# A change to a kernel

A Trainium2 kernel in Tile for eight cores. Each change is traced through the code before it is run; then its result is given, and at the end why.

## The inputs

From the reference program:

~~~python
kernel_name = 'mk_xattn_ffn_d1_seqx_r4_429465'
~~~

The reference program's inputs, by name, type and shape, before any split over the cores:

~~~text
x: bfloat16 [32, 256, 256]
ctx_1024: bfloat16 [32, 256, 256]
L0_xattn_wq: bfloat16 [256, 256]
L0_xattn_bq: bfloat16 [256]
L0_xattn_wk: bfloat16 [256, 256]
L0_xattn_bk: bfloat16 [256]
L0_xattn_wv: bfloat16 [256, 256]
L0_xattn_bv: bfloat16 [256]
L0_xattn_wo: bfloat16 [256, 256]
L0_xattn_bo: bfloat16 [256]
L0_ffn_Wg: bfloat16 [8, 256]
L0_ffn_W1: bfloat16 [8, 512, 256]
L0_ffn_b1: bfloat16 [8, 512]
L0_ffn_A1: bfloat16 [8, 16, 256]
L0_ffn_B1: bfloat16 [8, 512, 16]
L0_ffn_W2: bfloat16 [8, 256, 512]
L0_ffn_b2: bfloat16 [8, 256]
L0_ffn_A2: bfloat16 [8, 16, 512]
L0_ffn_B2: bfloat16 [8, 256, 16]
L0_ffn_W3: bfloat16 [8, 512, 256]
L0_ffn_b3: bfloat16 [8, 512]
L0_ffn_A3: bfloat16 [8, 16, 256]
L0_ffn_B3: bfloat16 [8, 512, 16]
~~~

## The kernel

This version passes the check below. Parts that the changes do not touch are left out, as marked.

~~~python
import numpy as np
import concourse.bass as bass
import concourse.tile as tile
from concourse import mybir
from contextlib import ExitStack
BF = mybir.dt.bfloat16
FP = mybir.dt.float16
F32 = mybir.dt.float32
I32 = mybir.dt.int32
U32 = mybir.dt.uint32
ALU = mybir.AluOpType
ACTF = mybir.ActivationFunctionType
AX = mybir.AxisListType.X
G8 = ("core_a", "core_b", "hbm")
GROUPS = [list(range(8))]
SAFE_BOUND = 70.0
def input_shard_spec():
    spec = {"x": (G8, None, None), "ctx_1024": (G8, None, None)}
    for n in ("W1", "A1", "B1", "W2", "A2", "B2", "W3", "A3", "B3"):
        spec["L0_ffn_" + n] = (G8, None, None)
    for n in ("b1", "b3"):
        spec["L0_ffn_" + n] = (G8, None)
    return spec
def make_consts():
    c = np.zeros((128, 416), np.float32)
    c[:, 0:128] = np.eye(128)
    c[16::32, 128] = 1.0
    for h in range(4):
        c[32 * h:32 * h + 16, 129 + h] = 1.0
        c[32 * h:32 * h + 32, 408 + h] = 1.0
    c[:, 133:261] = np.triu(np.ones((128, 128)), 1)
    c[:, 264:272] = np.arange(8)
    c[0:8, 272:280] = np.triu(np.ones((8, 8)), 1)
    c[0:8, 280:288] = np.triu(np.ones((8, 8)), 0)
    c[:, 288:408] = np.repeat(np.arange(15), 8)
    return c
def kernel(tc, ins, outs):
    nc = tc.nc
    xin, cin = ins["x"], ins["ctx_1024"]
    A = {k[len("L0_xattn_"):]: v for k, v in ins.items() if k.startswith("L0_xattn_")}
    M = {k[len("L0_ffn_"):]: v for k, v in ins.items() if k.startswith("L0_ffn_")}
    out = outs[0]
    NB = 4
    NT = 15
    const_d = nc.inline_tensor(make_consts(), name="const_c")
    es = ExitStack()
    with es:
        cp = es.enter_context(tc.sbuf_pool(name="const", bufs=1))
        wp = es.enter_context(tc.sbuf_pool(name="wall", bufs=1))
        ld_cm = tc.sbuf_pool(name="ld", bufs=1)
        ld = ld_cm.__enter__()
        wqT = cp.tile([128, 2, 16, 32], FP, name="wqT")
        wkT = cp.tile([128, 2, 16, 32], BF, name="wkT")
        va = cp.tile([128, NB, 2, 16, 17], BF, name="va")
        warm = ld.tile([128, 512], BF, name="warm")
        nc.vector.memset(warm[:], 0.0)
        nc.vector.memset(wkT[:], 0.0)
        nc.vector.memset(wqT[:], 0.0)
        nc.vector.memset(va[:, :, :, :, 16:17], 1.0)
        cst = cp.tile([128, 416], F32, name="cst")
        x_sb = cp.tile([128, 8, 256], BF, name="x_sb")
        c_sb = ld.tile([128, 8, 256], BF, name="c_sb")
        wn = {k: ld.tile([128, 2, 256], BF, name="n_" + k) for k in ("wq", "wk", "wv", "wo")}
        xr = xin.rearrange("b (i p) d -> p (b i) d", p=128)
        cr = cin.rearrange("b (i p) d -> p (b i) d", p=128)
        bqc = ld.tile([128, 2], BF, name="bqc")
        nc.sync.dma_start(out=x_sb[:, 0:4, :], in_=xr[:, 0:4, :])
        nc.scalar.dma_start(out=cst[:], in_=const_d[:, :])
        nc.gpsimd.dma_start(out=bqc[:], in_=A["bq"].rearrange("(c p) -> p c", p=128))
        nc.sync.dma_start(out=wn["wk"][:], in_=A["wk"].rearrange("(c p) d -> p c d", p=128))
        nc.scalar.dma_start(out=c_sb[:, 0:4, :], in_=cr[:, 0:4, :])
        nc.sync.dma_start(out=wn["wq"][:], in_=A["wq"].rearrange("(c p) d -> p c d", p=128))
        nc.sync.dma_start(out=wn["wv"][:], in_=A["wv"].rearrange("(c p) d -> p c d", p=128))
        nc.sync.dma_start(out=c_sb[:, 4:8, :], in_=cr[:, 4:8, :])
        nc.sync.dma_start(out=x_sb[:, 4:8, :], in_=xr[:, 4:8, :])
        bvc = cp.tile([128, 2], BF, name="bvc")
        nc.gpsimd.dma_start(out=bvc[:], in_=A["bv"].rearrange("(c p) -> p c", p=128))
        bor = cp.tile([1, 256], BF, name="bor")
        nc.gpsimd.dma_start(out=bor[:], in_=A["bo"].rearrange("(o d) -> o d", o=1))
        wgn = cp.tile([8, 256], BF, name="wgn")
        nc.gpsimd.dma_start(out=wgn[:], in_=M["Wg"][:, :])
        w1n = ld.tile([128, 4, 256], BF, name="w1n")
        w3n = ld.tile([128, 4, 256], BF, name="w3n")
        w2n = ld.tile([128, 2, 512], BF, name="w2n")
        nc.sync.dma_start(out=wn["wo"][:], in_=A["wo"].rearrange("(c p) d -> p c d", p=128))
        nc.sync.dma_start(out=w1n[:], in_=M["W1"].rearrange("e (c p) d -> p (e c) d", p=128))
        nc.sync.dma_start(out=w3n[:], in_=M["W3"].rearrange("e (c p) d -> p (e c) d", p=128))
        nc.sync.dma_start(out=w2n[:], in_=M["W2"].rearrange("e (c p) h -> p (e c) h", p=128))
        bn = {}
        for k, n in (("B1", 4), ("B3", 4), ("B2", 2)):
            bn[k] = ld.tile([128, n, 16], BF, name="n_" + k)
            nc.sync.dma_start(out=bn[k][:], in_=M[k].rearrange("e (c p) r -> p (e c) r", p=128))
        an = {}
        for k in ("A1", "A3"):
            an[k] = ld.tile([16, 256], BF, name="n_" + k)
            nc.sync.dma_start(out=an[k][:], in_=M[k].rearrange("e r d -> (e r) d"))
        an["A2"] = ld.tile([16, 512], BF, name="n_A2")
        nc.sync.dma_start(out=an["A2"][:], in_=M["A2"].rearrange("e r h -> (e r) h"))
        bcol = {}
        for k in ("b1", "b3"):
            bcol[k] = ld.tile([128, 4], BF, name="n_" + k)
            nc.sync.dma_start(out=bcol[k][:], in_=M[k].rearrange("e (c p) -> p (e c)", p=128))
        b2n = cp.tile([8, 256], BF, name="b2n")
        nc.sync.dma_start(out=b2n[:], in_=M["b2"][:, :])
        zd = [tc.dram_tile([NT * 128, 256], FP, name="zd%d" % h) for h in range(2)]
        yd = [tc.dram_tile([NT * 128, 256], BF, name="yd%d" % h) for h in range(2)]
        zero = cp.tile([128, 256], FP, name="zero")
        nc.vector.memset(zero[:], 0.0)
        for h in range(2):
            nc.sync.dma_start(out=zd[h][:].rearrange("(t p) d -> p t d", p=128),
                              in_=zero[:].unsqueeze(1).to_broadcast([128, NT, 256]))
        idf = cst[:, 0:128]
        kaug = cst[:, 128:129]
        hmask = cst[:, 408:412]
        blk = cp.tile([128, 4], BF, name="blk")
        nc.vector.tensor_copy(blk[:], cst[:, 129:133])
        idb = cp.tile([128, 128], BF, name="idb")
        idh = cp.tile([128, 128], FP, name="idh")
        onesr = cp.tile([1, 128], BF, name="onesr")
        neghalf = cp.tile([128, 8], F32, name="neghalf")
        nc.gpsimd.memset(onesr[:], 1.0)
        nc.gpsimd.memset(neghalf[:], -0.5)
        nc.vector.tensor_copy(idh[:], idf)
        nc.vector.tensor_copy(idb[:], idf)
        wvT = cp.tile([128, 2, 256], BF, name="wvT")
        woT = cp.tile([128, 2, 256], BF, name="woT")
        wgT = cp.tile([128, 2, 8], FP, name="wgT")
        bop = cp.tile([128, 256], F32, name="bop")
        wall = wp.tile([128, 8, 3072], FP, name="wall")
        wmine = wp.tile([128, 3072], FP, name="wmine")
        qT = cp.tile([128, NB, 4, 256], FP, name="qT")
        kT = cp.tile([128, NB, 4, 256], FP, name="kT")
        xres = cp.tile([128, 8, 256], F32, name="xres")
        x2 = cp.tile([128, 8, 256], F32, name="x2")
        z = cp.tile([128, 8, 256], FP, name="z")
        gates = cp.tile([128, 8, 8], F32, name="gates")
        wts = cp.tile([128, 8, 2], F32, name="wts")
        pos = cp.tile([128, 8, 2], U32, name="pos")
        triub = cp.tile([128, 128], BF, name="triub")
        onesb = cp.tile([128, 128], BF, name="onesb")
        trib = cp.tile([8, 16], BF, name="trib")
        nc.gpsimd.memset(onesb[:], 1.0)
        nc.vector.tensor_copy(triub[:], cst[:, 133:261])
        nc.vector.tensor_copy(trib[:], cst[0:8, 272:288])
        iota8 = cst[:, 264:272]
        def ln_stats(wk, src, nm):
            st = wk.tile([128, 2, 6], F32, name="st" + nm, tag="st")
            mv = wk.tile([128, 2, 2], F32, name="mv" + nm, tag="mv")
            for i in range(2):
                nc.vector.bn_stats(st[:, i, :], src[:, i, :])
            for i in range(2):
                nc.vector.bn_aggr(mv[:, i, :], st[:, i, :])
            rs = wk.tile([128, 2], F32, name="rs" + nm, tag="rs")
            nc.gpsimd.tensor_scalar(rs[:], mv[:, :, 1], 1e-5, None, ALU.add)
            nc.gpsimd.tensor_tensor(rs[:], rs[:], neghalf[:, 0:2], ALU.pow)
            return mv, rs
        def ln_norm(src, dst, mv, rs):
            for i in range(2):
                nc.vector.tensor_scalar(dst[:, i, :], src[:, i, :], mv[:, i, 0:1], rs[:, i:i + 1], ALU.subtract, ALU.mult)
            nc.vector.memset(dst[:, :, 255:256], 1.0)
        safe = cp.tile([1, 1], I32, name="safe")
        with tc.psum_pool(name="p0", bufs=1) as pp, tc.sbuf_pool(name="s0", bufs=2) as wk, tc.manual_schedule():
            wps = pp.tile([128, 512], F32, name="wps", tag="nq", bufs=1)
            for _ in range(9):
                nc.tensor.matmul(wps[:], lhsT=warm[:, 0:128], rhs=warm[:], start=True, stop=True)
            wqf = ld.tile([128, 2, 256], FP, name="wqf")
            wql = cp.tile([128, 2], F32, name="wql")
            def wtrans(k, dst, src, dt, idn):
                t_ps = pp.tile([128, 2, 256], dt, name="t_ps", tag="t", bufs=2)
                for dc in range(2):
                    for oc in range(2):
                        nc.tensor.transpose(t_ps[:, dc, oc * 128:(oc + 1) * 128], src[:, oc, dc * 128:(dc + 1) * 128], idn[:])
                if k in ("wq", "wk"):
                    for dc in range(2):
                        o_ = dst[:, dc, :, 0:16]
                        i_ = t_ps[:, dc, :].rearrange("p (h r) -> p h r", r=16)
                        if k == "wk":
                            nc.scalar.copy(o_, i_)
                        else:
                            nc.vector.tensor_scalar(o_, i_, 0.25, None, ALU.mult)
                else:
                    nc.vector.tensor_copy(dst[:], t_ps[:])
            xv = [x_sb[:, 2 * b:2 * b + 2, :] for b in range(NB)]
            lns, xns, xnTs, cTs = {}, {}, {}, {}
            def d_stats(b):
                lns[b] = ln_stats(wk, xv[b], "a")
            def d_norm(b):
                xns[b] = wk.tile([128, 2, 256], FP, name="xn")
                ln_norm(xv[b], xns[b], *lns[b])
            def trans_c(b):
                cb = c_sb[:, 2 * b:2 * b + 2, :]
                cTs[b] = wk.tile([128, 2, 256], BF, name="cT")
                t2 = pp.tile([128, 2, 256], BF, name="t2", tag="t", bufs=2)
                for i in range(2):
                    for dc in range(2):
                        nc.tensor.transpose(t2[:, dc, i * 128:(i + 1) * 128], cb[:, i, dc * 128:(dc + 1) * 128], idb[:])
                nc.scalar.copy(cTs[b][:], t2[:])
            def trans_x(b):
                xnTs[b] = wk.tile([128, 2, 256], FP, name="xnT")
                t1 = pp.tile([128, 2, 256], FP, name="t1", tag="t", bufs=2)
                for i in range(2):
                    for dc in range(2):
                        nc.tensor.transpose(t1[:, dc, i * 128:(i + 1) * 128], xns[b][:, i, dc * 128:(dc + 1) * 128], idh[:])
                nc.vector.tensor_copy(xnTs[b][:], t1[:])
            def proj(b, w_, s_, d_):
                for gp in range(2):
                    pj = pp.tile([128, 2, 256], F32, name="pj", tag="pj", bufs=4)
                    for k in range(2):
                        g = gp * 2 + k
                        for dc in range(2):
                            nc.tensor.matmul(pj[:, k, :],
                                             lhsT=w_[:, dc, 4 * g:4 * g + 4, :].rearrange("p h r -> p (h r)"),
                                             rhs=s_[:, dc, :], start=(dc == 0), stop=(dc == 1))
                    if d_ is kT:
                        nc.scalar.activation(d_[:, b, 2 * gp:2 * gp + 2, :], pj[:], ACTF.Identity, bias=kaug)
                    else:
                        nc.scalar.copy(d_[:, b, 2 * gp:2 * gp + 2, :], pj[:])
            def proj_v(b):
                pv = pp.tile([128, 2, 256], F32, name="pv", tag="pj", bufs=4)
                for tt in range(2):
                    for dc in range(2):
                        nc.tensor.matmul(pv[:, tt, :], lhsT=cTs[b][:, dc, tt * 128:(tt + 1) * 128], rhs=wvT[:, dc, :],
                                         start=(dc == 0), stop=(dc == 1))
                nc.vector.tensor_copy(va[:, b, :, :, 0:16], pv[:].rearrange("p t (h r) -> p t h r", r=16))
            nsq = pp.tile([128, 2, NB, 2, 16], F32, name="nsq", tag="nq", bufs=1)
            sqs = {}
            def square(b, j):
                t = (qT, kT)[j]
                sqs[b, j] = wk.tile([128, 4, 256], BF, name="sq%d" % j, bufs=NB)
                (nc.gpsimd if j and b < 2 else nc.vector).tensor_tensor(sqs[b, j][:], t[:, b], t[:, b], ALU.mult)
            def norms(b, j):
                for s in range(2):
                    for g in range(4):
                        nc.tensor.matmul(nsq[:, j, b, s, 4 * g:4 * g + 4], lhsT=sqs[b, j][:, g, s * 128:(s + 1) * 128],
                                         rhs=blk[:], start=True, stop=True)
            bts = {}
            def w_fold(wi, wk_, bk_, ak_):
                wf = wk.tile([128, 4, 256], FP, name="wf%d" % wi, bufs=1)
                lastc = wk.tile([128, 4], F32, name="lc%d" % wi, bufs=1)
                nc.gpsimd.tensor_copy(lastc[:], wk_[:, :, 255])
                for c in range(4):
                    nc.gpsimd.tensor_scalar(wf[:, c, :], wk_[:, c, :], lastc[:, c:c + 1], None, ALU.subtract)
                nc.gpsimd.tensor_copy(wf[:, :, 255], bcol[bk_][:])
                af = wk.tile([16, 256], FP, name="af%d" % wi, bufs=1)
                al = wk.tile([16, 1], F32, name="al%d" % wi, bufs=1)
                nc.gpsimd.tensor_copy(al[:], an[ak_][:, 255:256])
                nc.gpsimd.tensor_scalar(af[:], an[ak_][:], al[:, 0:1], None, ALU.subtract)
                bts[wi] = (wf, af)
            def w_prep(wi, Bk_):
                bt_ps = pp.tile([16, 512], BF, name="btp", tag="t", bufs=2)
                for c in range(4):
                    nc.tensor.transpose(bt_ps[:, c * 128:(c + 1) * 128], bn[Bk_][:, c, :], idb[:])
                bt = wk.tile([16, 512], FP, name="bt%d" % wi, bufs=1)
                nc.vector.tensor_copy(bt[:], bt_ps[:])
                bts[wi] += (bt,)
            def w_acc(wi, dc):
                wf, af, bt = bts[wi]
                acc = pp.tile([128, 512], F32, name="acc", tag="pj", bufs=4)
                nc.tensor.matmul(acc[:], lhsT=af[:, dc * 128:(dc + 1) * 128], rhs=bt[:], start=True, stop=False,
                                 skip_group_check=True)
                for c in range(4):
                    nc.tensor.matmul(acc[:, c * 128:(c + 1) * 128], lhsT=wf[:, c, dc * 128:(dc + 1) * 128],
                                     rhs=idh[:], start=False, stop=(c == 3), skip_group_check=True)
                nc.scalar.copy(wmine[:, wi * 1024 + dc * 512: wi * 1024 + (dc + 1) * 512], acc[:])
            def w2_prep():
                bt_ps = pp.tile([16, 256], BF, name="btp2", tag="t", bufs=2)
                for c in range(2):
                    nc.tensor.transpose(bt_ps[:, c * 128:(c + 1) * 128], bn["B2"][:, c, :], idb[:])
                bt2 = wk.tile([16, 256], BF, name="bt2", bufs=1)
                nc.vector.tensor_copy(bt2[:], bt_ps[:])
                bts[2] = bt2
            def w2_acc(hp):
                bt2 = bts[2]
                acc = pp.tile([128, 512], F32, name="acc2", tag="pj", bufs=4)
                for k in range(2):
                    hc = hp * 2 + k
                    nc.tensor.matmul(acc[:, k * 256:(k + 1) * 256], lhsT=an["A2"][:, hc * 128:(hc + 1) * 128], rhs=bt2[:],
                                     start=(k == 0), stop=False, skip_group_check=True)
                    for dc in range(2):
                        nc.tensor.matmul(acc[:, k * 256 + dc * 128:k * 256 + (dc + 1) * 128],
                                         lhsT=w2n[:, dc, hc * 128:(hc + 1) * 128], rhs=idb[:],
                                         start=False, stop=(k == 1 and dc == 1), skip_group_check=True)
                nc.scalar.copy(wmine[:, 2048 + hp * 512:2048 + (hp + 1) * 512], acc[:])
            d_stats(0)
            nc.vector.tensor_copy(wql[:], wn["wq"][:, :, 255])
            for c in range(2):
                nc.vector.tensor_scalar(wqf[:, c, :], wn["wq"][:, c, :], wql[:, c:c + 1], None, ALU.subtract)
            nc.vector.tensor_copy(wqf[:, :, 255], bqc[:])
            wtrans("wk", wkT, wn["wk"], BF, idb)
            trans_c(0)
            d_stats(1)
            d_norm(0)
            wtrans("wq", wqT, wqf, FP, idh)
            wtrans("wv", wvT, wn["wv"], BF, idb)
            proj(0, wkT, cTs[0], kT)
            for b in range(NB):
# ... lines 297 to 304 left out
                    d_stats(b + 2)
                square(b, 0)
                if b == 1:
                    w_fold(0, w1n, "b1", "A1")
                if b == 2:
                    w_fold(1, w3n, "b3", "A3")
                if b + 1 < NB:
                    proj(b + 1, wkT, cTs[b + 1], kT)
            for b in range(NB):
                norms(b, 0)
                norms(b, 1)
            nm2 = wk.tile([128, 2], F32, name="nm2")
            nc.vector.reduce_max(nm2[:], nsq[:].rearrange("p j b s h -> p j (b s h)"), axis=AX)
            nt_ = pp.tile([1, 2, 128], F32, name="nt_", tag="acc", bufs=1)
            for j in range(2):
                nc.tensor.matmul(nt_[:, j, :], lhsT=nm2[:, j:j + 1], rhs=idf, start=True, stop=True)
            nm1 = wk.tile([1, 2], F32, name="nm1")
            nc.vector.reduce_max(nm1[:], nt_[:], axis=AX)
            bmx = wk.tile([1, 1], F32, name="bmx")
            nc.vector.tensor_tensor(bmx[:], nm1[:, 0:1], nm1[:, 1:2], ALU.mult)
            nc.vector.tensor_scalar(safe[:], bmx[:], SAFE_BOUND * SAFE_BOUND, None, ALU.is_le)
            w_prep(0, "B1")
            w_prep(1, "B3")
            w2_prep()
            for dc in range(2):
                w_acc(0, dc)
            for dc in range(2):
                w_acc(1, dc)
            for hp in range(2):
                w2_acc(hp)
            wtrans("wo", woT, wn["wo"], BF, idb)
            bvr = wk.tile([128, 2, 128], BF, name="bvr", bufs=1)
            nc.vector.tensor_copy(bvr[:], bvc[:].unsqueeze(2).to_broadcast([128, 2, 128]))
            bo_ps = pp.tile([128, 256], F32, name="bo_ps", tag="acc", bufs=1)
            nc.tensor.matmul(bo_ps[:], lhsT=onesr[:], rhs=bor[:], start=True, stop=False)
            for dc in range(2):
                nc.tensor.matmul(bo_ps[:], lhsT=bvr[:, dc, :], rhs=woT[:, dc, :], start=False, stop=(dc == 1))
            nc.vector.tensor_copy(bop[:], bo_ps[:])
            wgf = wk.tile([8, 256], FP, name="wgf", bufs=1)
            wgl = wk.tile([8, 1], F32, name="wgl", bufs=1)
            nc.vector.tensor_copy(wgl[:], wgn[:, 255:256])
            nc.vector.tensor_scalar(wgf[:], wgn[:], wgl[:, 0:1], None, ALU.subtract)
            g_ps = pp.tile([128, 2, 8], FP, name="g_ps", tag="t", bufs=2)
            for dc in range(2):
                nc.tensor.transpose(g_ps[:, dc, :], wgf[:, dc * 128:(dc + 1) * 128], idh[0:8, 0:8])
            nc.vector.tensor_copy(wgT[:], g_ps[:])
        ld_cm.__exit__(None, None, None)
        sv = nc.values_load(safe[0:1, 0:1], min_val=0, max_val=1)
        with tc.If(sv < 1, preferred_fallthrough_block=False):
            with tc.psum_pool(name="pm", bufs=2) as pp, tc.sbuf_pool(name="sm", bufs=2) as wk:
                for b in range(NB):
                    for sc in range(2):
                        m = wk.tile([128, 4, 4], F32, name="m")
                        for g in range(4):
                            s_ps = pp.tile([128, 4, 512], F32, name="ms", bufs=1)
                            for hh in range(4):
                                nc.tensor.matmul(s_ps[:, hh, 0:256],
                                                 lhsT=qT[32 * hh:32 * hh + 32, b, g, sc * 128:(sc + 1) * 128],
                                                 rhs=kT[32 * hh:32 * hh + 32, b, g, :], start=True, stop=True)
                            nc.vector.reduce_max(m[:, g, :], s_ps[:, :, 0:256], axis=AX)
                        mz = wk.tile([128, 4, 4, 32], FP, name="mz")
                        nc.vector.memset(mz[:], 0.0)
                        nc.vector.tensor_scalar(mz[:, :, :, 16], m[:], -1.0, None, ALU.mult)
                        mt = pp.tile([128, 4, 128], FP, name="mt")
                        for g in range(4):
                            nc.tensor.transpose(mt[:, g, :], mz[:, g, :, :].rearrange("p h r -> p (h r)"), idh[:])
                        q_ = qT[:, b, :, sc * 128:(sc + 1) * 128]
                        nc.vector.tensor_tensor(q_, q_, mt[:], ALU.add)
        oh = cp.tile([128, 8, 2, 8], F32, name="oh")
        mask = cp.tile([128, 8, 8], BF, name="mask")
        rks = cp.tile([128, 8, 8], F32, name="rks")
        texp = [cp.tile([1, NT], I32, name="texp%d" % h) for h in range(2)]
        ntot = [cp.tile([1, 1], I32, name="ntot%d" % h) for h in range(2)]
        scat = [[], []]
        SYNC = mybir.DependencyInfo(mybir.DependencyClass.Sync, mybir.DependencyReason.DATA)
# ... lines 380 to 384 left out
        with tc.psum_pool(name="apsum", bufs=1) as pp, tc.sbuf_pool(name="awork", bufs=2) as wk, tc.manual_schedule():
            todo = {}
            winc.append(cc.remote_dma_broadcast_einops(wall[:], wmine[:], remote_sem=wrecv, repeat="R p f -> S p R f"))
            for b in range(NB):
                nc.gpsimd.tensor_tensor(xres[:, 2 * b:2 * b + 2, :], x_sb[:, 2 * b:2 * b + 2, :],
                                        bop[:].unsqueeze(1).to_broadcast([128, 2, 256]), ALU.add)
            def at(u, f, *a):
                todo.setdefault(u, []).append((f, a))
            st_, gTs = {}, {}
            def p_tr(b):
                oT = wk.tile([128, 2, 256], FP, name="oT")
                t3 = pp.tile([128, 2, 256], FP, name="t3", tag="mm", bufs=2)
                for dc in range(2):
                    for i in range(2):
                        nc.tensor.transpose(t3[:, dc, i * 128:(i + 1) * 128], st_[b][:, i, dc * 128:(dc + 1) * 128], idh[:])
                nc.vector.tensor_copy(oT[:], t3[:])
                st_[b] = oT
            def p_out(b):
                oT = st_[b]
                po = pp.tile([128, 2, 256], F32, name="po", tag="mm", bufs=2)
                for sc in range(2):
                    for dc in range(2):
                        nc.tensor.matmul(po[:, sc, :], lhsT=oT[:, dc, sc * 128:(sc + 1) * 128], rhs=woT[:, dc, :],
                                         start=(dc == 0), stop=(dc == 1))
                x2b = x2[:, 2 * b:2 * b + 2, :]
                nc.vector.tensor_tensor(x2b, po[:], xres[:, 2 * b:2 * b + 2, :], ALU.add)
                zb = z[:, 2 * b:2 * b + 2, :]
                ln_norm(x2b, zb, *ln_stats(wk, x2b, "b"))
            def p_zt(b):
                zb = z[:, 2 * b:2 * b + 2, :]
                zT = wk.tile([128, 2, 256], FP, name="zT")
                t4 = pp.tile([128, 2, 256], FP, name="t4", tag="mm", bufs=2)
                for i in range(2):
                    for dc in range(2):
                        nc.tensor.transpose(t4[:, dc, i * 128:(i + 1) * 128], zb[:, i, dc * 128:(dc + 1) * 128], idh[:])
                nc.vector.tensor_copy(zT[:], t4[:])
                st_[b] = zT
            def p_lg(b):
                zT = st_[b]
                lg = pp.tile([128, 2, 8], F32, name="lg", tag="mm", bufs=2)
# ... lines 425 to 428 left out
                l_sb = wk.tile([128, 2, 8], F32, name="l_sb")
                nc.vector.tensor_copy(l_sb[:], lg[:])
                mx = wk.tile([128, 2, 8], F32, name="mx")
                ix = wk.tile([128, 2, 8], U32, name="ix")
# ... lines 433 to 436 left out
                ixf = wk.tile([128, 2, 2], F32, name="ixf")
                nc.vector.tensor_copy(ixf[:], ix[:, :, 0:2])
                ohb = oh[:, 2 * b:2 * b + 2, :, :]
                nc.vector.tensor_tensor(ohb, iota8.unsqueeze(1).unsqueeze(1).to_broadcast([128, 2, 2, 8]),
                                        ixf[:].unsqueeze(3).to_broadcast([128, 2, 2, 8]), ALU.is_equal)
                nc.vector.tensor_tensor(mask[:, 2 * b:2 * b + 2, :], ohb[:, :, 0, :], ohb[:, :, 1, :], ALU.add)
                dd = wk.tile([128, 2], F32, name="dd")
                nc.vector.tensor_tensor(dd[:], mx[:, :, 0], mx[:, :, 1], ALU.subtract)
                st_[b] = dd
            def p_rank(b):
                dd = st_[b]
                rk = pp.tile([128, 2, 8], F32, name="rk", tag="mm", bufs=2)
                q0 = (b // 2) * 4
                for i in range(2):
                    q = 2 * b + i
                    nc.tensor.matmul(rk[:, i, :], lhsT=triub[:], rhs=mask[:, q, :], start=True, stop=(q == q0))
                    for qq in range(q0, q):
                        nc.tensor.matmul(rk[:, i, :], lhsT=onesb[:], rhs=mask[:, qq, :], start=False, stop=(qq == q - 1))
                nc.vector.tensor_copy(rks[:, 2 * b:2 * b + 2, :], rk[:])
                th = wk.tile([128, 2], F32, name="th")
                nc.scalar.activation(th[:], dd[:], ACTF.Tanh, scale=0.5)
                wb = wts[:, 2 * b:2 * b + 2, :]
                nc.vector.tensor_scalar(wb[:, :, 0], th[:], 0.5, 0.5, ALU.mult, ALU.add)
                nc.vector.tensor_scalar(wb[:, :, 1], th[:], -0.5, 0.5, ALU.mult, ALU.add)
                gp = wk.tile([128, 2, 2, 8], F32, name="gp")
                nc.gpsimd.tensor_tensor(gp[:], oh[:, 2 * b:2 * b + 2], wb.unsqueeze(3).to_broadcast([128, 2, 2, 8]), ALU.mult)
                nc.gpsimd.tensor_tensor(gates[:, 2 * b:2 * b + 2, :], gp[:, :, 0, :], gp[:, :, 1, :], ALU.add)
            def p_b2a(b):
                gT_ps = pp.tile([8, 256], F32, name="gT_ps", tag="mm", bufs=2)
                for i in range(2):
                    nc.tensor.transpose(gT_ps[:, i * 128:(i + 1) * 128], gates[:, 2 * b + i, :], idf)
                gTs[b] = wk.tile([8, 256], BF, name="gT")
                nc.vector.tensor_copy(gTs[b][:], gT_ps[:])
            def p_b2b(b):
                b_ps = pp.tile([128, 2, 256], F32, name="b_ps", tag="mm", bufs=2)
                for i in range(2):
                    nc.tensor.matmul(b_ps[:, i, :], lhsT=gTs[b][:, i * 128:(i + 1) * 128], rhs=b2n[:], start=True, stop=True)
                nc.vector.tensor_tensor(x2[:, 2 * b:2 * b + 2, :], x2[:, 2 * b:2 * b + 2, :], b_ps[:], ALU.add)
            def p_cnt(h):
                cn = pp.tile([8, 1], F32, name="cn", tag="mm", bufs=2)
                for q in range(4):
                    nc.tensor.matmul(cn[:], lhsT=mask[:, 4 * h + q, :], rhs=onesb[:, 0:1], start=(q == 0), stop=(q == 3))
                ni = wk.tile([8, 1], I32, name="ni")
                nc.vector.tensor_scalar(ni[:], cn[:], 127.0, None, ALU.add)
                nc.vector.tensor_scalar(ni[:], ni[:], 7, None, ALU.logical_shift_right)
                nb = wk.tile([8, 128], BF, name="nb")
                nc.vector.tensor_copy(nb[:], ni[:].to_broadcast([8, 128]))
                st_["n", h] = nb
            def p_pos(h):
                nb = st_["n", h]
                bs = pp.tile([128, 16], F32, name="bs", tag="mm", bufs=2)
                nc.tensor.matmul(bs[:], lhsT=nb[:], rhs=trib[:], start=True, stop=True)
                bse = wk.tile([128, 16], F32, name="bse")
                nc.vector.tensor_copy(bse[:], bs[:])
                rb = wk.tile([128, 4, 8], F32, name="rb")
                nc.vector.scalar_tensor_tensor(rb[:], bse[:, 0:8].unsqueeze(1).to_broadcast([128, 4, 8]), 128.0,
                                               rks[:, 4 * h:4 * h + 4, :], ALU.mult, ALU.add)
                pr = wk.tile([128, 4, 2, 8], F32, name="pr")
                nc.vector.tensor_tensor(pr[:], oh[:, 4 * h:4 * h + 4], rb[:].unsqueeze(2).to_broadcast([128, 4, 2, 8]), ALU.mult)
                pf = wk.tile([128, 4, 2], F32, name="pf")
                nc.vector.reduce_sum(pf[:], pr[:], axis=AX)
                nc.vector.tensor_copy(pos[:, 4 * h:4 * h + 4, :], pf[:])
                te = wk.tile([1, NT, 8], F32, name="te")
                nc.vector.tensor_tensor(te[:], bse[0:1, 8:16].unsqueeze(1).to_broadcast([1, NT, 8]),
                                        cst[0:1, 288:408].rearrange("p (t e) -> p t e", e=8), ALU.is_le)
                tf = wk.tile([1, NT], F32, name="tf")
                nc.vector.reduce_sum(tf[:], te[:], axis=AX)
                nc.vector.tensor_scalar(texp[h][:], tf[:], 7.0, None, ALU.min)
                nc.vector.tensor_copy(ntot[h][:], bse[0:1, 15:16])
            def p_scat(h, q):
                for k in range(2):
                    ins_ = nc.gpsimd.indirect_dma_start(
                        out=zd[h][:, :], out_offset=bass.IndirectOffsetOnAxis(ap=pos[:, 4 * h + q, k:k + 1], axis=0),
                        in_=z[:, 4 * h + q, :], in_offset=None)
                    key = "scatter%d" % h
                    tc.declare_no_dep(ins_.ins, group=key, reason="routed rows have slots of their own")
                    tc.add_to_no_dep_group(key, ins_.ins)
                    scat[h].append(ins_.ins)
            for b in range(NB):
                u0 = 8 * b + 8
                d = (0, 1, 5, 6, 7, 8, 9) if b < 3 else (0, 1, 2, 3, 4, 5, 6)
                at(u0 + d[0], p_tr, b)
                at(u0 + d[1], p_out, b)
                at(u0 + d[2], p_zt, b)
                at(u0 + d[3], p_lg, b)
                at(u0 + d[4], p_rank, b)
                if b % 2:
                    at(u0 + d[4], p_cnt, b // 2)
                    at(u0 + d[5], p_pos, b // 2)
                    for q in range(4):
                        at(u0 + d[5], p_scat, b // 2, q)
                at(u0 + d[5], p_b2a, b)
                at(u0 + d[6], p_b2b, b)
            NU = NB * 8
            osbs = {}
            o_ps = {}
            pTs = {}
            qm = wk.tile([128, 2, 4, 4, 256], FP, name="qm", bufs=1)
            def q_mask(b, j):
                nc.vector.tensor_scalar(qm[:, b % 2, j], qT[:, b], hmask[:, j:j + 1], None, ALU.mult)
            for j in range(4):
                q_mask(0, j)
                for b in range(1, NB):
                    at(8 * b - 5 + j, q_mask, b, j)
            def scores(u):
                if True:
                    b, hp = u // 8, u % 8
                    s_ps = pp.tile([128, 2, 2, 256], F32, name="s_ps", tag="s", bufs=2)
                    pT = wk.tile([128, 2, 2, 256], BF, name="pT", tag="pT", bufs=3)
                    pTs[u] = pT
                    g, j0 = hp // 2, 2 * (hp % 2)
                    for tt in range(2):
                        nc.tensor.matmul(s_ps[:, tt], lhsT=kT[:, b, g, tt * 128:(tt + 1) * 128],
                                         rhs=qm[:, b % 2, j0:j0 + 2, g, :], start=True, stop=True)
                    nc.scalar.activation(pT[:], s_ps[:], ACTF.Exp)
            scores(0)
            for u in range(NU):
                if u + 1 < NU:
                    scores(u + 1)
                for v in (u,):
                    b, hp = v // 8, v % 8
                    hq = hp // 4
                    if hp % 4 == 0:
                        o_ps[0] = pp.tile([128, 2, 8, 17], F32, name="o", tag="o", bufs=2)
# ... lines 561 to 567 left out
                    if hp % 4 == 3:
                        if hq == 0:
                            st_[b] = wk.tile([128, 2, 256], FP, name="osb")
                        rc = wk.tile([128, 2, 8], F32, name="rc", tag="rc")
                        nc.vector.reciprocal(rc[:], o_ps[0][:, :, :, 16])
                        nc.vector.tensor_tensor(st_[b][:, :, hq * 128:(hq + 1) * 128].rearrange("p s (h r) -> p s h r", r=16),
                                                o_ps[0][:, :, :, 0:16],
                                                rc[:].unsqueeze(3).to_broadcast([128, 2, 8, 16]), ALU.mult)
                for f, a in todo.get(u, ()):
                    f(*a)
            def load_tiles(h):
                zg = wk.tile([128, NT, 256], FP, name="zg%d" % h, bufs=1)
                for c in range(0, NT, 5):
                    ld = nc.sync.dma_start(out=zg[:, c:c + 5, :],
                                           in_=zd[h][c * 128:(c + 5) * 128, :].rearrange("(t p) d -> p t d", p=128))
                    for s_ in scat[h]:
                        tc.add_manual_dep(ld.ins, s_.name, SYNC, reason="rows of every scatter")
                return zg
            def expert_tiles(h, zg, t0, t1, step):
                zT, gs, gT = {}, {}, {}
                _, ev = nc.values_load_multi_w_load_instructions(
                    texp[h][0:1, t0:t1], engines=[mybir.EngineType.PE], min_val=0, max_val=7,
                    skip_runtime_bounds_check_because="clamped to 7 by the router")
                def s0(t):
                    tz = pp.tile([128, 2, 128], FP, name="tz", tag="mm", bufs=2)
                    for dc in range(2):
                        nc.tensor.transpose(tz[:, dc, :], zg[:, t, dc * 128:(dc + 1) * 128], idh[:])
                    zT[t] = wk.tile([128, 2, 128], FP, name="zTt", tag="zTt", bufs=3)
                    nc.scalar.copy(zT[t][:], tz[:])
                def s1(t):
                    hh = pp.tile([128, 2, 512], F32, name="hh", tag="s", bufs=2)
                    for wi in range(2):
                        for dc in range(2):
                            o_ = wi * 1024 + dc * 512
                            nc.tensor.matmul(hh[:, wi, :], lhsT=zT[t][:, dc, :],
                                             rhs=wall[:, bass.ds(ev[t - t0], 1), o_:o_ + 512].rearrange("p o f -> p (o f)"),
                                             start=(dc == 0), stop=(dc == 1))
                    sl = wk.tile([128, 512], BF, name="sl", tag="sl")
                    nc.scalar.activation(sl[:], hh[:, 0, :], ACTF.Silu)
                    gs[t] = wk.tile([128, 512], BF, name="gg", tag="gg")
                    nc.vector.tensor_tensor(gs[t][:], sl[:], hh[:, 1, :], ALU.mult)
                def s2(t):
                    tg = pp.tile([128, 4, 128], BF, name="tg", tag="mm", bufs=2)
                    for c in range(4):
                        nc.tensor.transpose(tg[:, c, :], gs[t][:, c * 128:(c + 1) * 128], idb[:])
                    gT[t] = wk.tile([128, 4, 128], BF, name="gTt", tag="gTt")
                    nc.vector.tensor_copy(gT[t][:], tg[:])
                def s3(t):
                    y = pp.tile([128, 256], F32, name="y", tag="o", bufs=2)
                    for c in range(4):
                        o_ = 2048 + c * 256
                        nc.tensor.matmul(y[:], lhsT=gT[t][:, c, :],
                                         rhs=wall[:, bass.ds(ev[t - t0], 1), o_:o_ + 256].rearrange("p o f -> p (o f)"),
                                         start=(c == 0), stop=(c == 3))
                    yb = wk.tile([128, 256], BF, name="yb", tag="yb", bufs=3)
                    nc.scalar.copy(yb[:], y[:])
                    nc.sync.dma_start(out=yd[h][t * 128:(t + 1) * 128, :], in_=yb[:])
# ... lines 625 to 639 left out
            def c_gather(b):
                yg = wk.tile([128, 2, 2, 256], BF, name="yg", tag="yg", bufs=2)
                for i in range(2):
                    for k in range(2):
                        nc.gpsimd.indirect_dma_start(
                            out=yg[:, i, k, :], out_offset=None, in_=yd[b // 2][:, :],
                            in_offset=bass.IndirectOffsetOnAxis(ap=pos[:, 2 * b + i, k:k + 1], axis=0))
                ygs[b] = yg
            def c_out(b):
                yg = ygs[b]
                ob = wk.tile([128, 2, 256], BF, name="ob", tag="ob")
# ... lines 651 to 654 left out
                every = wk.tile([128, 8, 512], BF, name="every", tag="every", bufs=2)
# ... lines 656 to 663 left out
            SB = NU + NT + 2
# ... lines 665 to 678 left out
~~~

## The check

Each version is built for the chip and then run in the instruction-level simulator with its race detector on. The run must end, and the outputs must be finite and agree with the reference within bounds. A version can fail by a data race, a semaphore race, a deadlock, NaN or inf, wrong values, a read of memory that it has not written, or a refusal by the build. The simulator fills memory that was never written with NaN and refuses most reads of bytes that still belong to an earlier tile. Tile gives a tile its slot at its first write; tiles of one tag take their slots in the order in which the code first writes them, while other ready work may be reordered; a deadlock over slots is found when the kernel is built. The race detector takes semaphore waits and drains, with what follows from them, as order. Queue order serves between TensorE's matmuls and transposes, except in the row-tile case below; on another engine it does not order a compute instruction's write after an earlier compute instruction's read, whatever the distance. It also counts as data races, when nothing orders them, two engines on one PSUM bank and 32-partition quadrant, reads included; two matmuls from different row tiles of one tiling mode into one bank and quadrant; and two Pool instructions in which different Q7 cores both read or both write the same 16 partitions, the cores being counted from each operand's start partition. A wait on an engine's compute instruction covers its earlier compute instructions. Most reads of SBUF or PSUM bytes last written under another tensor's name are refused, padding included.

## Change 1, to the kernel above

~~~diff
--- before.py
+++ after.py
@@ -22,7 +22,7 @@
         spec["L0_ffn_" + n] = (G8, None)
     return spec
 def make_consts():
-    c = np.zeros((128, 416), np.float32)
+    c = np.zeros((128, 440), np.float32)
     c[:, 0:128] = np.eye(128)
     c[16::32, 128] = 1.0
     for h in range(4):
@@ -33,6 +33,8 @@
     c[0:8, 272:280] = np.triu(np.ones((8, 8)), 1)
     c[0:8, 280:288] = np.triu(np.ones((8, 8)), 0)
     c[:, 288:408] = np.repeat(np.arange(15), 8)
+    c[:, 416:424] = 512 * np.arange(8)
+    c[:, 424:439] = 128 * np.arange(15)
     return c
 def kernel(tc, ins, outs):
     nc = tc.nc
@@ -57,7 +59,7 @@
         nc.vector.memset(wkT[:], 0.0)
         nc.vector.memset(wqT[:], 0.0)
         nc.vector.memset(va[:, :, :, :, 16:17], 1.0)
-        cst = cp.tile([128, 416], F32, name="cst")
+        cst = cp.tile([128, 440], F32, name="cst")
         x_sb = cp.tile([128, 8, 256], BF, name="x_sb")
         c_sb = ld.tile([128, 8, 256], BF, name="c_sb")
         wn = {k: ld.tile([128, 2, 256], BF, name="n_" + k) for k in ("wq", "wk", "wv", "wo")}
@@ -102,13 +104,13 @@
             nc.sync.dma_start(out=bcol[k][:], in_=M[k].rearrange("e (c p) -> p (e c)", p=128))
         b2n = cp.tile([8, 256], BF, name="b2n")
         nc.sync.dma_start(out=b2n[:], in_=M["b2"][:, :])
-        zd = [tc.dram_tile([NT * 128, 256], FP, name="zd%d" % h) for h in range(2)]
+        zd = [tc.dram_tile([4096, 256], FP, name="zd%d" % h) for h in range(2)]
         yd = [tc.dram_tile([NT * 128, 256], BF, name="yd%d" % h) for h in range(2)]
         zero = cp.tile([128, 256], FP, name="zero")
         nc.vector.memset(zero[:], 0.0)
         for h in range(2):
             nc.sync.dma_start(out=zd[h][:].rearrange("(t p) d -> p t d", p=128),
-                              in_=zero[:].unsqueeze(1).to_broadcast([128, NT, 256]))
+                              in_=zero[:].unsqueeze(1).to_broadcast([128, 32, 256]))
         idf = cst[:, 0:128]
         kaug = cst[:, 128:129]
         hmask = cst[:, 408:412]
@@ -136,6 +138,7 @@
         gates = cp.tile([128, 8, 8], F32, name="gates")
         wts = cp.tile([128, 8, 2], F32, name="wts")
         pos = cp.tile([128, 8, 2], U32, name="pos")
+        posz = cp.tile([128, 8, 2], U32, name="posz")
         triub = cp.tile([128, 128], BF, name="triub")
         onesb = cp.tile([128, 128], BF, name="onesb")
         trib = cp.tile([8, 16], BF, name="trib")
@@ -234,17 +237,17 @@
                         nc.tensor.matmul(nsq[:, j, b, s, 4 * g:4 * g + 4], lhsT=sqs[b, j][:, g, s * 128:(s + 1) * 128],
                                          rhs=blk[:], start=True, stop=True)
             bts = {}
-            def w_fold(wi, wk_, bk_, ak_):
+            def w_fold(eng, wi, wk_, bk_, ak_):
                 wf = wk.tile([128, 4, 256], FP, name="wf%d" % wi, bufs=1)
                 lastc = wk.tile([128, 4], F32, name="lc%d" % wi, bufs=1)
-                nc.gpsimd.tensor_copy(lastc[:], wk_[:, :, 255])
+                eng.tensor_copy(lastc[:], wk_[:, :, 255])
                 for c in range(4):
-                    nc.gpsimd.tensor_scalar(wf[:, c, :], wk_[:, c, :], lastc[:, c:c + 1], None, ALU.subtract)
-                nc.gpsimd.tensor_copy(wf[:, :, 255], bcol[bk_][:])
+                    eng.tensor_scalar(wf[:, c, :], wk_[:, c, :], lastc[:, c:c + 1], None, ALU.subtract)
+                eng.tensor_copy(wf[:, :, 255], bcol[bk_][:])
                 af = wk.tile([16, 256], FP, name="af%d" % wi, bufs=1)
                 al = wk.tile([16, 1], F32, name="al%d" % wi, bufs=1)
-                nc.gpsimd.tensor_copy(al[:], an[ak_][:, 255:256])
-                nc.gpsimd.tensor_scalar(af[:], an[ak_][:], al[:, 0:1], None, ALU.subtract)
+                eng.tensor_copy(al[:], an[ak_][:, 255:256])
+                eng.tensor_scalar(af[:], an[ak_][:], al[:, 0:1], None, ALU.subtract)
                 bts[wi] = (wf, af)
             def w_prep(wi, Bk_):
                 bt_ps = pp.tile([16, 512], BF, name="btp", tag="t", bufs=2)
@@ -281,6 +284,23 @@
                                          lhsT=w2n[:, dc, hc * 128:(hc + 1) * 128], rhs=idb[:],
                                          start=False, stop=(k == 1 and dc == 1), skip_group_check=True)
                 nc.scalar.copy(wmine[:, 2048 + hp * 512:2048 + (hp + 1) * 512], acc[:])
+            def out_weights():
+                wtrans("wo", woT, wn["wo"], BF, idb)
+                bvr = wk.tile([128, 2, 128], BF, name="bvr", bufs=1)
+                nc.vector.tensor_copy(bvr[:], bvc[:].unsqueeze(2).to_broadcast([128, 2, 128]))
+                bo_ps = pp.tile([128, 256], F32, name="bo_ps", tag="nq2", bufs=1)
+                nc.tensor.matmul(bo_ps[:], lhsT=onesr[:], rhs=bor[:], start=True, stop=False)
+                for dc in range(2):
+                    nc.tensor.matmul(bo_ps[:], lhsT=bvr[:, dc, :], rhs=woT[:, dc, :], start=False, stop=(dc == 1))
+                nc.vector.tensor_copy(bop[:], bo_ps[:])
+                wgf = wk.tile([8, 256], FP, name="wgf", bufs=1)
+                wgl = wk.tile([8, 1], F32, name="wgl", bufs=1)
+                nc.vector.tensor_copy(wgl[:], wgn[:, 255:256])
+                nc.vector.tensor_scalar(wgf[:], wgn[:], wgl[:, 0:1], None, ALU.subtract)
+                g_ps = pp.tile([128, 2, 8], FP, name="g_ps", tag="t", bufs=2)
+                for dc in range(2):
+                    nc.tensor.transpose(g_ps[:, dc, :], wgf[:, dc * 128:(dc + 1) * 128], idh[0:8, 0:8])
+                nc.vector.tensor_copy(wgT[:], g_ps[:])
             d_stats(0)
             nc.vector.tensor_copy(wql[:], wn["wq"][:, :, 255])
             for c in range(2):
@@ -305,9 +325,8 @@
                     d_stats(b + 2)
                 square(b, 0)
                 if b == 1:
-                    w_fold(0, w1n, "b1", "A1")
-                if b == 2:
-                    w_fold(1, w3n, "b3", "A3")
+                    w_fold(nc.gpsimd, 0, w1n, "b1", "A1")
+                    out_weights()
                 if b + 1 < NB:
                     proj(b + 1, wkT, cTs[b + 1], kT)
             for b in range(NB):
@@ -315,7 +334,7 @@
                 norms(b, 1)
             nm2 = wk.tile([128, 2], F32, name="nm2")
             nc.vector.reduce_max(nm2[:], nsq[:].rearrange("p j b s h -> p j (b s h)"), axis=AX)
-            nt_ = pp.tile([1, 2, 128], F32, name="nt_", tag="acc", bufs=1)
+            nt_ = pp.tile([1, 2, 128], F32, name="nt_", tag="nq2", bufs=1)
             for j in range(2):
                 nc.tensor.matmul(nt_[:, j, :], lhsT=nm2[:, j:j + 1], rhs=idf, start=True, stop=True)
             nm1 = wk.tile([1, 2], F32, name="nm1")
@@ -323,6 +342,7 @@
             bmx = wk.tile([1, 1], F32, name="bmx")
             nc.vector.tensor_tensor(bmx[:], nm1[:, 0:1], nm1[:, 1:2], ALU.mult)
             nc.vector.tensor_scalar(safe[:], bmx[:], SAFE_BOUND * SAFE_BOUND, None, ALU.is_le)
+            w_fold(nc.vector, 1, w3n, "b3", "A3")
             w_prep(0, "B1")
             w_prep(1, "B3")
             w2_prep()
@@ -332,22 +352,6 @@
                 w_acc(1, dc)
             for hp in range(2):
                 w2_acc(hp)
-            wtrans("wo", woT, wn["wo"], BF, idb)
-            bvr = wk.tile([128, 2, 128], BF, name="bvr", bufs=1)
-            nc.vector.tensor_copy(bvr[:], bvc[:].unsqueeze(2).to_broadcast([128, 2, 128]))
-            bo_ps = pp.tile([128, 256], F32, name="bo_ps", tag="acc", bufs=1)
-            nc.tensor.matmul(bo_ps[:], lhsT=onesr[:], rhs=bor[:], start=True, stop=False)
-            for dc in range(2):
-                nc.tensor.matmul(bo_ps[:], lhsT=bvr[:, dc, :], rhs=woT[:, dc, :], start=False, stop=(dc == 1))
-            nc.vector.tensor_copy(bop[:], bo_ps[:])
-            wgf = wk.tile([8, 256], FP, name="wgf", bufs=1)
-            wgl = wk.tile([8, 1], F32, name="wgl", bufs=1)
-            nc.vector.tensor_copy(wgl[:], wgn[:, 255:256])
-            nc.vector.tensor_scalar(wgf[:], wgn[:], wgl[:, 0:1], None, ALU.subtract)
-            g_ps = pp.tile([128, 2, 8], FP, name="g_ps", tag="t", bufs=2)
-            for dc in range(2):
-                nc.tensor.transpose(g_ps[:, dc, :], wgf[:, dc * 128:(dc + 1) * 128], idh[0:8, 0:8])
-            nc.vector.tensor_copy(wgT[:], g_ps[:])
         ld_cm.__exit__(None, None, None)
         sv = nc.values_load(safe[0:1, 0:1], min_val=0, max_val=1)
         with tc.If(sv < 1, preferred_fallthrough_block=False):
@@ -373,6 +377,7 @@
         oh = cp.tile([128, 8, 2, 8], F32, name="oh")
         mask = cp.tile([128, 8, 8], BF, name="mask")
         rks = cp.tile([128, 8, 8], F32, name="rks")
+        trow = [cp.tile([1, NT], I32, name="trow%d" % h) for h in range(2)]
         texp = [cp.tile([1, NT], I32, name="texp%d" % h) for h in range(2)]
         ntot = [cp.tile([1, 1], I32, name="ntot%d" % h) for h in range(2)]
         scat = [[], []]
@@ -453,6 +458,13 @@
                     for qq in range(q0, q):
                         nc.tensor.matmul(rk[:, i, :], lhsT=onesb[:], rhs=mask[:, qq, :], start=False, stop=(qq == q - 1))
                 nc.vector.tensor_copy(rks[:, 2 * b:2 * b + 2, :], rk[:])
+                rz = wk.tile([128, 2, 8], F32, name="rz")
+                nc.vector.tensor_tensor(rz[:], rk[:], cst[:, 416:424].unsqueeze(1).to_broadcast([128, 2, 8]), ALU.add)
+                pz = wk.tile([128, 2, 2, 8], F32, name="pz")
+                nc.vector.tensor_tensor(pz[:], oh[:, 2 * b:2 * b + 2], rz[:].unsqueeze(2).to_broadcast([128, 2, 2, 8]), ALU.mult)
+                pzf = wk.tile([128, 2, 2], F32, name="pzf")
+                nc.vector.reduce_sum(pzf[:], pz[:], axis=AX)
+                nc.vector.tensor_copy(posz[:, 2 * b:2 * b + 2, :], pzf[:])
                 th = wk.tile([128, 2], F32, name="th")
                 nc.scalar.activation(th[:], dd[:], ACTF.Tanh, scale=0.5)
                 wb = wts[:, 2 * b:2 * b + 2, :]
@@ -501,12 +513,21 @@
                                         cst[0:1, 288:408].rearrange("p (t e) -> p t e", e=8), ALU.is_le)
                 tf = wk.tile([1, NT], F32, name="tf")
                 nc.vector.reduce_sum(tf[:], te[:], axis=AX)
-                nc.vector.tensor_scalar(texp[h][:], tf[:], 7.0, None, ALU.min)
+                nc.vector.tensor_scalar(tf[:], tf[:], 7.0, None, ALU.min)
+                nc.vector.tensor_copy(texp[h][:], tf[:])
+                nt8 = wk.tile([1, 8], F32, name="nt8")
+                nc.vector.tensor_tensor(nt8[:], bse[0:1, 8:16], bse[0:1, 0:8], ALU.subtract)
+                nc.vector.tensor_tensor(te[:], te[:], nt8[:].unsqueeze(1).to_broadcast([1, NT, 8]), ALU.mult)
+                tx = wk.tile([1, NT], F32, name="tx")
+                nc.vector.reduce_sum(tx[:], te[:], axis=AX)
+                nc.vector.scalar_tensor_tensor(tx[:], tx[:], -128.0, cst[0:1, 424:439], ALU.mult, ALU.add)
+                nc.vector.scalar_tensor_tensor(tx[:], tf[:], 512.0, tx[:], ALU.mult, ALU.add)
+                nc.vector.tensor_scalar(trow[h][:], tx[:], 3968.0, None, ALU.min)
                 nc.vector.tensor_copy(ntot[h][:], bse[0:1, 15:16])
             def p_scat(h, q):
                 for k in range(2):
                     ins_ = nc.gpsimd.indirect_dma_start(
-                        out=zd[h][:, :], out_offset=bass.IndirectOffsetOnAxis(ap=pos[:, 4 * h + q, k:k + 1], axis=0),
+                        out=zd[h][:, :], out_offset=bass.IndirectOffsetOnAxis(ap=posz[:, 4 * h + q, k:k + 1], axis=0),
                         in_=z[:, 4 * h + q, :], in_offset=None)
                     key = "scatter%d" % h
                     tc.declare_no_dep(ins_.ins, group=key, reason="routed rows have slots of their own")
@@ -514,19 +535,19 @@
                     scat[h].append(ins_.ins)
             for b in range(NB):
                 u0 = 8 * b + 8
-                d = (0, 1, 5, 6, 7, 8, 9) if b < 3 else (0, 1, 2, 3, 4, 5, 6)
+                d = (0, 1, 5, 6, 8, 9, 10, 12) if b < 3 else (0, 1, 2, 3, 4, 5, 6, 7)
                 at(u0 + d[0], p_tr, b)
                 at(u0 + d[1], p_out, b)
                 at(u0 + d[2], p_zt, b)
                 at(u0 + d[3], p_lg, b)
                 at(u0 + d[4], p_rank, b)
+                for i in range(2):
+                    at(u0 + d[4], p_scat, b // 2, 2 * (b % 2) + i)
                 if b % 2:
-                    at(u0 + d[4], p_cnt, b // 2)
-                    at(u0 + d[5], p_pos, b // 2)
-                    for q in range(4):
-                        at(u0 + d[5], p_scat, b // 2, q)
-                at(u0 + d[5], p_b2a, b)
-                at(u0 + d[6], p_b2b, b)
+                    at(u0 + d[5], p_cnt, b // 2)
+                    at(u0 + d[7], p_pos, b // 2)
+                at(u0 + d[6], p_b2a, b)
+                at(u0 + d[7], p_b2b, b)
             NU = NB * 8
             osbs = {}
             o_ps = {}
@@ -535,7 +556,10 @@
             def q_mask(b, j):
                 nc.vector.tensor_scalar(qm[:, b % 2, j], qT[:, b], hmask[:, j:j + 1], None, ALU.mult)
             for j in range(4):
-                q_mask(0, j)
+                if j < 2:
+                    q_mask(0, j)
+                else:
+                    at(0, q_mask, 0, j)
                 for b in range(1, NB):
                     at(8 * b - 5 + j, q_mask, b, j)
             def scores(u):
@@ -577,9 +601,11 @@
                     f(*a)
             def load_tiles(h):
                 zg = wk.tile([128, NT, 256], FP, name="zg%d" % h, bufs=1)
-                for c in range(0, NT, 5):
-                    ld = nc.sync.dma_start(out=zg[:, c:c + 5, :],
-                                           in_=zd[h][c * 128:(c + 5) * 128, :].rearrange("(t p) d -> p t d", p=128))
+                _, rv = nc.values_load_multi_w_load_instructions(
+                    trow[h][0:1, 0:NT], engines=[mybir.EngineType.SP], min_val=0, max_val=3968,
+                    skip_runtime_bounds_check_because="clamped to 3968 by the router")
+                for t in range(NT):
+                    ld = nc.sync.dma_start(out=zg[:, t, :], in_=zd[h][bass.ds(rv[t], 128), :])
                     for s_ in scat[h]:
                         tc.add_manual_dep(ld.ins, s_.name, SYNC, reason="rows of every scatter")
                 return zg
~~~

### Trace

1. The diff, hunk by hunk:
   - `make_consts` and `cst`: 416 to 440 columns. 416:424 hold 512·e, 424:439 hold 128·t.
   - `zd`: 1920 to 4096 rows, and the zero fill repeats 32 times.
   - New tile `posz`, [128, 8, 2] U32.
   - `w_fold` takes an engine; the W3 fold moves to VectorE, after `safe`.
   - `out_weights()` gathers the wo/bo/Wg block and runs at `b == 1`. `bo_ps` and `nt_` move from PSUM tag "acc" to "nq2".
   - New `trow[h]`, [1, 15] I32.
   - `p_rank` gains `rz`, `pz`, `pzf` and the write of `posz`.
   - `p_pos` computes `trow`; `p_scat` uses `posz`.
   - The offset tuple `d` gets eight entries; scatters follow each `p_rank`.
   - `q_mask(0, j)` for j = 2, 3 moves to `at(0, ...)`.
   - `load_tiles`: 15 loads at SP registers `rv[t]`.

2. Constants. Old use ends at 408:412 (`hmask`). 416:424 and 424:439 are disjoint from it, and the tile and the array are both 440 wide, so `const_d[:, :]` fills all of `cst`. That is 24·4 = 96 bytes more per partition; no space question arises.

3. DRAM rows. `zd` holds 8 regions of 512 rows. One half h has 4 chunks of 128 tokens, and a token picks an expert at most once, so a rank is at most 511. The largest row is 7·512 + 511 = 4095. The fill covers 32·128 = 4096 rows. Every row is defined.

4. PSUM in `p0`. "nq" takes 1 bank, "t" 2, "pj" 4, "nq2" 1, which makes 8. `bo_ps` is [128, 256] F32, 1 KiB; `nt_` is [1, 2, 128] F32, 1 KiB. The first write of the tag is now `bo_ps` (at b = 1) and the second `nt_`. `bo_ps` is freed by `tensor_copy(bop[:], bo_ps[:])`, which nothing after `nt_` must precede. No cycle.

5. `out_weights` inputs: `wn["wo"]`, `bvc`, `bor`, `wgn`, `onesr`, `idb` and `idh` are all written in lines traced ahead of the loop. `woT`, `bop` and `wgT` are first read in the later phase. `g_ps` is a fp16 transpose of fp16 input, as the PSUM page in the Trainium skill has transposes write the input dtype.

6. `w_fold(nc.vector, 1, ...)` precedes `w_prep(1, "B3")`, which does `bts[wi] += (bt,)`. So `bts[1]` exists. VectorE takes a [P, 1] F32 scalar `lastc[:, c:c + 1]`; it is legal, and both inputs start at partition 0.

7. `posz` arithmetic. `rz` = rank + 512·e, masked by the one-hot `oh`, and summed over the 8 experts, gives one exact value below 4096. `rk` is the only PSUM input of the `tensor_tensor`; `cst` is in SBUF. `posz` for chunk pair b is written in `p_rank(b)`, and the scatters `p_scat(b // 2, 2 * (b % 2) + i)` name q = 0, 1 for b = 0 and q = 2, 3 for b = 1. Column 4h + q = 2b + i matches what `p_rank(b)` wrote, and that call was registered at the same u first.

8. `trow` arithmetic. For tile t, `te` marks experts whose inclusive tile end is ≤ t. `nt8` is inclusive minus exclusive, the tile count per expert, so the masked sum is the start tile of the current expert. Row = 128·t − 128·start + 512·expert. With counts (2, 1, ...) tile 2 gives 256 − 256 + 512 = 512, the first row of expert 1. Past the end, `tf` is clamped to 7 and the row to 3968, and 3968 + 128 = 4096 stays inside. The order matters: `tf` is clamped before use, `te` is overwritten only after its sum. Values are right.

9. Schedule offsets. For b = 1, u0 = 16: rank and scatters at 24, `p_cnt` at 25, `p_b2a` at 26, `p_pos` and `p_b2b` at 28. For b = 3, u0 = 32: 36, 37, 38, 39. `st_["n", h]` is set before `p_pos`, and `gTs[b]` before `p_b2b`. The calls to `load_tiles` are in omitted lines, so whether they come after unit 28 and 39 cannot be seen here. Whether SP registers suffice for 15 values also is not shown; the Trainium skill does not say.

10. `q_mask`. Who writes `qm[:, 0, 2:4]` before its first read? The writer was, before the change, four calls ahead of the units. Now only j = 0 and 1 run there: `if j < 2: q_mask(0, j)`. The others go to `at(0, q_mask, 0, j)`, which only appends to `todo[0]`.

11. The reader. `scores(u)` has `g, j0 = hp // 2, 2 * (hp % 2)` and streams `qm[:, b % 2, j0:j0 + 2, g, :]`. The calls in order:
   - `scores(0)`: hp = 0, j0 = 0, reads `qm[:, 0, 0:2, 0, :]`, written.
   - u = 0: the body opens with `if u + 1 < NU: scores(u + 1)`, so `scores(1)` comes next: hp = 1, g = 0, j0 = 2, reading `qm[:, 0, 2:4, 0, :]`.
   - only at the end of that same trip does `for f, a in todo.get(u, ())` run `q_mask(0, 2)` and `q_mask(0, 3)`.

   The read is therefore traced before the write.

12. Could the dependency tracking repair this? Dependencies are taken from the traced access history: a write after a traced read is a WAR edge, so `q_mask(0, 2)` would wait for the matmul of `scores(1)` and not the reverse. The block is also under `tc.manual_schedule()`. No printed line makes TensorE wait for the later write.

13. Comparison with the other b. For b = 1, `at(8 * b - 5 + j)` gives units 3 to 6, and the first reader, `scores(8)`, is called at u = 7. For b = 2 units 11 to 14 precede u = 15; for b = 3 units 19 to 22 precede u = 23. Those hold. For b = 0 the entry would have to run before u = 0's `scores(1)`, and unit 0 does not.

14. What lies in those bytes? `qm` is 2·4·4·256·2 = 16 KiB per partition, and its slot is taken by `q_mask(0, 0)`. `q_mask(0, 0)` and `(0, 1)` fill the first 4 KiB. The range for j = 2, 3 is the next 4 KiB, with no writer yet. The pool `awork` opens after `ld` and `s0` are closed, so these bytes probably held tiles of those pools (`c_sb`, `w1n`, the `sq` tiles). Such a read is refused as another tile's data. If the bytes were never used, they hold NaN and the matmul of `scores(1)` reads unwritten memory.

15. Weighing. Steps 2 to 8 close. Step 9 leaves two unseen points, the place of `load_tiles` and the register count. Step 11 is certain on every schedule, since the order is fixed by the loop text: `scores(1)` reads half of a tile that its `q_mask` writes later. Its first sign is expected to be the refused or unwritten read; NaN carried through `Exp` is the second candidate, a build refusal the third. Forecast: failure by a read of memory not yet written under this tile.

Verdict before the run: it reads memory that it has not written, or goes out of bounds (chance of passing: 4 in 100).

### Result

The version read memory that it had not written, or went out of bounds.

~~~text
concourse.bass_interp.WorkerFailure: Worker process crashed during simulation: 1 (exit code 1), 2 (exit code 1), 3 (exit code 1), 4 (exit code 1), 5 (exit code 1), 6 (exit code 1), 7 (exit code 1), 8 (exit code 1)
Worker 1 raised RuntimeError: Attempt to read data for sbuf tensor qm_996 (id: 134) accessed memory that's potentially conflicting with
- c_sb_113 (line 64, id: 12)
- n_wk_115 (line 65, id: 14)
(The other workers' errors are in this exception's `raised`, and on stderr.)
~~~

## Trying a fix

Step 11 found it: `qm_996` is `qm`, and `scores(1)` reads `qm[:, 0, 2:4, 0, :]`, whose bytes still belong to `c_sb_113` and `n_wk_115`. The two deferred masks must be traced before `scores(1)`; right after `scores(0)` they still stay behind the first scores.

~~~diff
--- before.py
+++ after.py
@@ -559,6 +559,4 @@
                 if j < 2:
                     q_mask(0, j)
-                else:
-                    at(0, q_mask, 0, j)
                 for b in range(1, NB):
                     at(8 * b - 5 + j, q_mask, b, j)
@@ -575,4 +573,6 @@
                     nc.scalar.activation(pT[:], s_ps[:], ACTF.Exp)
             scores(0)
+            for j in range(2, 4):
+                q_mask(0, j)
             for u in range(NU):
                 if u + 1 < NU:
~~~

`scores(0)` reads only j = 0 and 1; j = 2 and 3 are then written before `scores(1)` reads them, so every reader of `qm` has its writer traced first. No tile or byte is added. The risk is a second fault behind this one: the unseen calls of `load_tiles` could come before `p_pos` at units 28 and 39, or 15 SP registers could be too many. Both seem less likely than a pass. Chance of passing: 77 in 100.

The patched version passed the check.

The run confirms that tracing both masks between `scores(0)` and `scores(1)` removes the refused read; the patched version was not run on a chip. This cures the fault, and the added order is the one that `scores(1)` needs. The patch gives up placing the two masks behind `scores(1)`. Of the two risks in the forecast, the place of `load_tiles` and the register count, neither stopped the run.

## Why change 1 failed

The rule that decides comes from the check's text: most reads of bytes that still belong to an earlier tile are refused, and this one was. Dependencies follow the order in which the code issues accesses, so a writer issued after a reader can only wait for it. Before the change, the loop issued all four masks of batch 0 ahead of `scores(0)`, which protected these reads.

A chip would be harmed too, by the code's own order: the scores of heads 2 and 3 of group 0, batch 0 would come from stale bytes (not run).

The trace in hindsight. The forecast was right. Steps 10 and 11 decided it. Step 14 named `c_sb` among the likely former owners, and the message confirms that tile; its other guesses, `w1n` and the `sq` tiles, are not in the message.

Two statements in the trace are false, without bearing on the forecast. Step 5 says that `woT` is first read in the later phase; `out_weights` itself reads it, in the matmuls into `bo_ps`, after `wtrans` has written it. Step 15 says that `scores(1)` reads half of a tile; it reads 1 KiB of the 16 KiB per partition, all of it in the unwritten j = 2 and 3.

Step 9 left two doubts, the place of `load_tiles` and the SP registers. The patched version touches neither and passes, so they are settled for the simulator.

To carry over. When a tile's writes are moved into a deferred per-step list, check whether that list runs before or after the step's prefetch of the next unit, and trace the first unit's reads of every slice against it.
